# A change to a kernel

A Trainium2 kernel in raw Bass. Each change is traced through the code before it is run; then its result is given, and at the end why.

## The inputs

The reference program's inputs, by name, type and shape:

~~~text
x: float32 [8, 512, 256]
cond_256: float32 [8, 64]
L0_cond_attn_gamma_w: float32 [256, 64]
L0_cond_attn_beta_w: float32 [256, 64]
L0_cond_W_q: float32 [256, 256]
L0_cond_W_k: float32 [256, 256]
L0_cond_W_v: float32 [256, 256]
L0_cond_W_o: float32 [256, 256]
L0_cond_attn_alpha_w: float32 [256, 64]
L0_cond_ffn_gamma_w: float32 [256, 64]
L0_cond_ffn_beta_w: float32 [256, 64]
L0_cond_gate_w: float32 [1024, 256]
L0_cond_hidden_w: float32 [1024, 256]
L0_cond_out_w: float32 [256, 1024]
L0_cond_out_b: float32 [256]
L0_cond_ffn_alpha_w: float32 [256, 64]
L1_cond_weight: float32 [256]
L1_cond_bias: float32 [256]
L1_cond_lin_w: float32 [256, 64]
L1_cond_lin_b: float32 [256]
~~~

## The kernel

This version passes the check below. Parts that the changes do not touch are left out, as marked.

~~~python
from contextlib import ExitStack
import concourse.bass as bass
from concourse import mybir
F32 = mybir.dt.float32
F32R = mybir.dt.float32r
ALU = mybir.AluOpType
ACT = mybir.ActivationFunctionType
AX = mybir.AxisListType
P = 128
B = 8
T = 512
D = 256
KC = D // P
TT = T // P
NH = 16
DH = D // NH
HG = 4
NG = NH // HG
DT = 64
VW = DH + 1
HID = 4 * D
JC = HID // P
EPS_RMS = 1e-6
EPS_LN = 1e-5
SCALE = (NH / D) ** 0.5
UNITS = NG * TT
NU = B * UNITS
DS = T * NH // 2 // P
HT = T // 2
PIECES = 12
PIECE_AT = (1, 3, 4, 5, 6, 7, 8, 9, 11, 12, 16, 18)
LEAD = 6
LEAD_IN = 10
GH_AT = 28
LAG = 2
NE = 2 * B * JC
TAIL = NU - GH_AT
LAST = GH_AT + LAG + NE + 6
SCHEDULE = (("TR", 1, 1), ("FT", 1, -2), ("MT", 1, 0), ("Q", 0, 1), ("V", 0, 1), ("K", 0, 1), ("MT", 2, 0), ("WO", 0, -1),
            ("WO", 1, -1), ("FT", 0, -1), ("MT", 3, 0), ("Q", 1, 1), ("V", 1, 1), ("K", 1, 1), ("MT", 0, 1),
            ("TR", 0, 2))
PRO = [("COEF", 0, 0), ("TR", 0, 0), ("TR", 1, 0), ("Q", 0, 0), ("K", 0, 0), ("Q", 1, 0), ("K", 1, 0), ("V", 0, 0),
       ("V", 1, 0), ("COEF", 1, 0), ("TAB", 0, 0), ("MT", 0, 0), ("TR", 0, 1)]
MOVED = {("FT", 1, B - 2): NU - 3, ("FT", 1, B - 1): NU + 13, ("WO", 0, B - 1): NU + 6, ("WO", 1, B - 1): NU + 7}
MOVED_TO = {n: job for job, n in MOVED.items()}
def job_at(n):
    if n in MOVED_TO:
        return MOVED_TO[n]
    kind, i, d = SCHEDULE[n % UNITS]
    b = n // UNITS + d
    return (kind, i, b) if n >= 0 and 0 <= b < B and (kind, i, b) not in MOVED else None
MIDDLE = {0: (("TR", 1, 1),), 1: (("MT", 1, 0), ("Q", 0, 1)), 3: (("V", 0, 1),), 4: (("K", 0, 1),),
          5: (("MT", 2, 0), ("Q", 1, 1)), 7: (("WO", 0, -1),), 8: (("WO", 1, -1),), 9: (("MT", 3, 0), ("FT", 0, -1)),
          11: (("V", 1, 1),), 12: (("K", 1, 1),), 13: (("MT", 0, 1), ("FT", 1, -1)), 15: (("TR", 0, 2),)}
TURN = {GH_AT: [("K", 1, 2)], GH_AT + 1: [("MT", 0, 2)], GH_AT + 2: [("V", 1, 2)], GH_AT + 6: [("FT", 1, 0)]}
def jobs_at(n):
    if n in TURN:
        return TURN[n]
    if GH_AT <= n < NU:
        b = n // UNITS
        return [(kind, i, b + d) for kind, i, d in MIDDLE.get(n % UNITS, ()) if 0 <= b + d < B]
    return [job_at(n)] if job_at(n) else []
JOB_UNIT = {job: n for n in range(LAST) for job in jobs_at(n)}
JOBS = PRO + list(JOB_UNIT)
JOB_NO = {job: no + 1 for no, job in enumerate(JOBS)}
CH = 4
CHUNKS = TAIL // JC * JC // CH
CHUNK_AT = GH_AT + CH + 1
RING = 5
def chunk_at(n):
    c = (n - CHUNK_AT) // CH
    return c if n >= CHUNK_AT and (n - CHUNK_AT) % CH == 0 and c < CHUNKS else None
def order_at(n):
    jobs = jobs_at(n)
    chunk = [("F", chunk_at(n))] if chunk_at(n) is not None else []
    return [job for job in jobs if job[0] == "MT"] + chunk + [job for job in jobs if job[0] != "MT"]
def late_job(n):
    if GH_AT <= n < NU and n % 2 and order_at(n) and order_at(n)[-1][0] in ("Q", "FT", "TR"):
        return order_at(n)[-1]
    return None
SC = sorted([(CHUNK_AT + CH * c, 0, ("F", c)) for c in range(CHUNKS)]
            + [(GH_AT + LAG + JC * (hf + 1), 0, ("H", hf)) for hf in range(CHUNKS * CH // JC, 2 * B)]
            + [(n, 1, job) for job, n in JOB_UNIT.items() if job[0] == "WO"])
SC_NO = {what: no + 1 for no, (_, _, what) in enumerate(SC)}
def last_part(hf):
    return ("F", (hf + 1) * JC // CH - 1) if (hf + 1) * JC <= CHUNKS * CH else ("H", hf)
def build(nc, dram):
    with ExitStack() as ctx:
        def sb(name, shape, dt=F32):
            return ctx.enter_context(nc.sbuf_tensor(name, shape, dt))
        def ps(name, shape):
            return ctx.enter_context(nc.psum_tensor(name, shape, F32))
        def sem(name):
            return ctx.enter_context(nc.semaphore(name))
# ... lines 95 to 155 left out
        ps_m = ps("ps_m", [P, 2, T])
# ... lines 157 to 161 left out
        stack_d = nc.dram_tensor("stack_scratch", (2, 2, HG, P * T), F32, kind="Internal").ap()
        o_d = nc.dram_tensor("out_scratch", (2, 2, P, T), F32, kind="Internal").ap()
        tab_d = nc.dram_tensor("table_scratch", (4, B, D), F32, kind="Internal").ap()
        r_d = nc.dram_tensor("reciprocal_scratch", (2, P * DS), F32, kind="Internal").ap()
# ... lines 166 to 190 left out
        def writes(b, q):
            return 4 * b + q - 2
        def reads(b, g):
            return b - (g < 2)
        def w_first(w, k):
            return w[:, 0, 2 * P * k:2 * P * (k + 1)].rearrange("p (g i n) -> p g i n", g=2, i=2)
        def w_first_raw(k):
            return w_raw[:, k, 0:2, 0:P].rearrange("p i (g n) -> p g i n", g=2)
        def pair_of(mp):
            if mp < 2 * TT:
                return mp % TT, mp // TT
            return mp // 2, mp % 2
        def maxima_at(n):
            if n < 2:
                return range(LEAD_IN + 3 * n, LEAD_IN + 3 * n + 3)
            if n < GH_AT:
                return range(2 * (n + LEAD), 2 * (n + LEAD) + 2)
            if n < GH_AT + 2:
                first = 2 * (GH_AT + LEAD) + 3 * (n - GH_AT)
                return range(first, first + 3)
            return range(2 * (n + LEAD + 1), min(2 * (n + LEAD + 1) + 2, 2 * NU))
        turn = []
        for n in range(GH_AT):
            maxima = list(maxima_at(n))
            turn += [("S", 2 * n), ("M", maxima[0]), ("S", 2 * n + 1)] + [("M", mp) for mp in maxima[1:]]
        turn_no = {what: no for no, what in enumerate(turn)}
        def in_turn(no):
            return (ps_s, ps_m, ps_x)[no % 3]
        def score_pair(n, j):
            return in_turn(turn_no["S", 2 * n + j]) if n < GH_AT else ps_s
        def max_pair(mp):
            if mp < LEAD_IN:
                return (ps_m, ps_x)[mp % 2]
            return in_turn(turn_no["M", mp]) if mp < 2 * (GH_AT + LEAD) else ps_m
        def last_in(kind, bank):
            return max(i for no, (k, i) in enumerate(turn) if k == kind and in_turn(no) is bank)
        def gh_banks(e):
            return ps_x if e < TAIL else (ps_m, ps_x, ps_s)[(e - TAIL) % 3]
        def g_part(e):
            return gh_banks(e)[:, 0, 0:HT]
        def h_part(e):
            return gh_banks(e)[:, 1, 0:HT]
        def o_read_c(c):
            return on_lo[:, c, :].bitcast(F32)
        def qk_stage(b, q):
            if b > 0:
                return qk_hi[:], qk_lo[:]
            return (a[:, q % 2, :] for a in ((first_hi, first_lo) if q < 2 else (on_hi, on_lo)))
        def stack_direct(queue, g, j, i):
            hi, lo = (a.bitcast(F32) for a in qk_stage(0, g))
            r = 64 * i + 32 * j
            for t, src in enumerate(((hi, lo, hi), (hi, hi, lo))[i]):
                queue.dma_start((qs, ks)[i][t::4, g, j].bitcast(F32), src[r:r + 32]).then_inc(direct_in[g][j], 16)
        def first_max_rows(queue, hl):
            r = 4 * hl + 3
            queue.wait_ge((m_hi_r, m_lo_r)[hl], 1)
            queue.dma_start(qs[r:r + 65:64, 0].rearrange("s j n -> s (j n)").bitcast(F32),
                            m_hl[:, hl, :].bitcast(F32)).then_inc(m_in, 16)
        def store_last(queue, t):
            queue.wait_ge(z_last_r, 3 + t)
            queue.dma_start(dram["out"][B - 1][:, 2 + t, :], xr[:, (B - 1) % 2, 2 + t]).then_inc(out_w[1][(B - 1) % 2], 16)
        def gh_user(e):
            users = [d for d in range(e) if gh_banks(d) is gh_banks(e)]
            return users[-1] if users else None
        block = ctx.enter_context(nc.Block())
        @block.sync
        def _(sp):
# ... lines 258 to 277 left out
            def stack_write(b, q):
                i, c = q % 2, q // 2
                sp.wait_ge(qk_lo_r, 4 * b + q + 1)
                for g in (2 * c, 2 * c + 1):
                    if reads(b, g) > 0:
                        sp.wait_ge(stack_in[g], 32 * reads(b, g))
                rows = stack_d[i, c].rearrange("j (r t n) -> (j r) t n", t=4, n=T)
                hi, lo = qk_stage(b, q)
                for t, src in enumerate(((hi, lo, hi), (hi, hi, lo))[i]):
                    sp.dma_start(rows[:, t, :], src.bitcast(F32)).then_inc(scr_w, 16)
# ... lines 288 to 297 left out
            def max_rows(b, g):
                n = NG * b + g
                for hl, made in ((0, m_hi_r), (1, m_lo_r)):
                    r = 4 * hl + 3
                    sp.wait_ge(made, n + 1)
                    sp.dma_start(qs[r:r + 65:64, g].rearrange("s j n -> s (j n)").bitcast(F32),
                                 m_hl[:, hl, :].bitcast(F32)).then_inc(m_in, 16)
            def o_write(b, g):
                sp.wait_ge(o_r, NG * b + g + 1)
                if b > 0:
                    sp.wait_ge(den_in, 16 * (2 * (b - 1) + g // 2 + 1))
                    sp.wait_ge(oc_in, 16 * (2 * (b - 1) + g // 2 + 1))
                sp.dma_start(o_d[g // 2, g % 2], o_raw[:]).then_inc(o_w, 16)
            def o_read(b, c):
                k = 2 * b + c
                sp.wait_ge(o_w, 16 * (NG * b + 2 * c + 2))
                sp.wait_ge(rec_w, 16 * k)
                sp.dma_start(d_s[:], o_d[c].rearrange("g (i r) (e n) -> (g i) r e n", r=2 * DH, n=DS)[:, DH])\
                  .then_inc(den_in, 16)
                if b > 0:
                    sp.wait_ge(job_full, JOB_NO["WO", 1, b - 1])
                else:
                    sp.wait_ge(scr_w, 48 * 2)
                rows = o_d[c].rearrange("g (i k d) n -> k (g i) d n", i=HG, k=2)
                sp.dma_start(o_read_c(c), rows[0]).then_inc(oc_in, 16)
            def rec_write(b, c):
                k = 2 * b + c
                sp.wait_ge(rec_r, k + 1)
                if b > 0:
                    sp.wait_ge(rec_in, 16 * (k - 1))
                sp.dma_start(r_d[c].rearrange("(p n) -> p n", n=DS), d_s[:]).then_inc(rec_w, 16)
            def rec_read(b, c):
                k = 2 * b + c
                sp.wait_ge(rec_w, 16 * (k + 1))
                sp.wait_ge(olo_r, k)
                sp.dma_start(d_c[:], r_d[c].rearrange("(h r n) -> h r n", r=1, n=T)
                             .broadcast_to([NH // 2, DH, T])).then_inc(rec_in, 16)
# ... lines 335 to 345 left out
            def load_xa(b):
                sp.wait_ge(xhat_r, TT * b)
                sp.dma_start(xa[:], dram["x"][b]).then_inc(xa_in, 16)
            def load_xr(b, h):
                if b < 2:
                    sp.wait_ge(piece_lo, PIECES - 2 if b == 0 else PIECES)
                else:
                    sp.wait_ge(out_w[h][b % 2], 16 * (b // 2))
                sp.dma_start(xr[:, b % 2, 2 * h:2 * h + 2], dram["x"][b][:, 2 * h:2 * h + 2, :]).then_inc(xr_in[h][b % 2], 16)
            def load_tab_a(b):
                if b > 0:
                    sp.wait_ge(bias_r, 2 * b)
                sp.dma_start(tab_a[:], tab_d[0:2, b, :].partition_broadcast(P)).then_inc(tab_a_in, 16)
            def load_tab_b(b):
                if b > 0:
                    sp.wait_ge(z_r, 8 * b)
                sp.dma_start(tab_b[:], tab_d[3, b, :].partition_broadcast(P)).then_inc(tab_b_in, 16)
            def load_tab_f(b):
                if b > 0:
                    sp.wait_ge(sc_r, SC_NO[last_part(2 * b - 1)])
                sp.dma_start(tab_f[:], tab_d[2, b, :].partition_broadcast(P)).then_inc(tab_f_in, 16)
            def swap_halves(b, h):
                hf = 2 * b + h
                sp.wait_ge(n2_lo_r, 2 * (hf + 1))
                if b > 0:
                    sp.wait_ge(gh_full, JC * (hf - 1))
                for r in range(2):
                    sp.dma_start(n2_x[64 * r:64 * r + 64, h].bitcast(F32), n2[64 - 64 * r:128 - 64 * r, h].bitcast(F32))\
                      .then_inc(n2_x_in[h], 16)
            def store(b, h):
                if 2 * b + h == 2 * B - 1:
                    store_last(sp, 0)
                    return
                sp.wait_ge(z_r, 4 * (2 * b + h + 1))
                sp.dma_start(dram["out"][b][:, 2 * h:2 * h + 2, :], xr[:, b % 2, 2 * h:2 * h + 2]).then_inc(out_w[h][b % 2], 16)
# ... lines 381 to 398 left out
            def unit(n):
                b, u = n // UNITS, n % UNITS
                def at(k, d):
                    return u == k and 0 <= b + d < B
                if at(0, 0) and b > 1:
                    stack_read(b, 3)
                if at(0, -1):
                    o_write(b - 1, 3)
                if at(1, -1) and b > 1:
                    o_read(b - 1, 1)
                if at(2, -3):
                    store(b - 3, 1)
                if at(2, -2):
                    load_tab_b(b - 2)
                if late_job(n - 2) and late_job(n - 2)[:2] == ("FT", 1):
                    swap_halves(late_job(n - 2)[2], 1)
                if n > NU and job_at(n - 1) == ("FT", 1, B - 1):
                    swap_halves(B - 1, 1)
                if ("FT", 1, 0) in jobs_at(n - 1):
                    swap_halves(0, 1)
                if at(2, 0):
                    max_rows(b, 1)
                if n == UNITS + 2:
                    o_read(0, 1)
                    stack_read(1, 3)
                if at(3, -1) and b > 1:
                    rec_write(b - 1, 1)
                    rec_read(b - 1, 1)
                if at(3, -1) and b > 1:
# ... lines 428 to 444 left out
                    stack_read(b + 1, 0)
                if at(7, 1) and n >= GH_AT:
                    stack_write(b + 1, 2)
                if at(8, 1):
                    stack_read(b + 1, 1)
                if at(8, 0):
                    o_write(b, 1)
                if at(9, 0) and b > 0:
                    o_read(b, 0)
                if at(10 if n < GH_AT or n >= NU else 11, -1) and JOB_UNIT["FT", 0, b - 1] + 3 > n:
                    swap_halves(b - 1, 0)
                if at(10, 0):
                    max_rows(b, 3)
                if n == 10:
                    o_read(0, 0)
                if at(11, 0) and b > 0:
                    rec_write(b, 0)
                    rec_read(b, 0)
                if at(11, 1) and n < GH_AT:
                    stack_write(b + 1, 2)
                if at(12, -2):
                    store(b - 2, 0)
                if at(12, 0):
                    o_write(b, 2)
                if n == 13:
                    rec_write(0, 0)
                    rec_read(0, 0)
                if at(13, 0):
                    load_xr(b, 0)
                if at(13, 1):
                    stack_write(b + 1, 3)
                if at(14, 1):
                    max_rows(b + 1, 0)
                if at(14 if b > 1 else 15, 1):
                    stack_read(b + 1, 2)
                if at(15, 3):
                    load_xa(b + 3)
                if at(15, 0):
                    load_tab_a(b)
# ... lines 484 to 494 left out
        def _(pool):
# ... lines 496 to 506 left out
            def root(out, var, eps, made):
                roots[0] += 1
                pool.tensor_scalar(out, var, eps, None, ALU.add).then_inc(eps_r, 1)
                pool.wait_ge(eps_r, roots[0])
                pool.tensor_tensor(out, out, minus_half[:, 0:out.shape[1]], ALU.pow).then_inc(made, 1)
            def root1(b):
                pool.wait_ge(sq1, TT * (b + 1))
                if b > 1:
                    pool.wait_ge(xhat_r, TT * (b - 1))
                root(rstd1[:, b % 2], ss1[:, b % 2], EPS_RMS, rstd1_r)
            def n_low(b, k):
                pool.wait_ge(yn_r, 2 * b + k + 1)
                if b > 0:
                    pool.wait_ge(job_full, JOB_NO["V", 1, b - 1])
                pool.tensor_tensor(n_lo[:, k, :], y_n[:, k, :], n_hi[:, k, :].bitcast(F32), ALU.subtract)\
                    .then_inc(n_lo_r, 1)
# ... lines 523 to 530 left out
            def split_piece(w):
                pool.wait_ge(piece_in[w % 4], 32 * (w // 4 + 1) if w < 8 else 80)
                if w < 8:
                    cols = slice(T * (w % 2), T * (w % 2) + T)
                    hi, lo = gh_hi[:, w // 2, cols], gh_lo[:, w // 2, cols]
                else:
                    rows = slice(2 * (w - 8), 2 * (w - 8) + 2)
                    hi, lo = (a[:, rows].rearrange("p j n -> p (j n)") for a in (ow_hi, ow_lo))
                pool.tensor_copy(hi, piece[:, w % 4]).then_inc(piece_hi, 1)
                pool.wait_ge(piece_hi, w + 1)
                pool.tensor_tensor(lo, piece[:, w % 4], hi.bitcast(F32), ALU.subtract).then_inc(piece_lo, 1)
            def a_low(e):
                pool.wait_ge(a_hi_r, e + 1)
                if e >= RING:
                    pool.wait_ge(f_done, e - RING + 1)
                pool.tensor_tensor(a_lo[:, e % RING, :], act_y[:, e % 2, :], a_hi[:, e % RING, :].bitcast(F32), ALU.subtract)\
                    .then_inc(a_lo_r, 1)
            def o_norm(b, c):
                k = 2 * b + c
                pool.wait_ge(oc_in, 16 * (k + 1))
                pool.wait_ge(rec_in, 16 * (k + 1))
                pool.tensor_tensor(d_c[:], o_read_c(c), d_c[:], ALU.mult).then_inc(omul_r, 1)
            def o_low(b, c):
                pool.wait_ge(ohi_r, 2 * b + c + 1)
                pool.tensor_tensor(on_lo[:, c, :], d_c[:], on_hi[:, c, :].bitcast(F32), ALU.subtract).then_inc(olo_r, 1)
            def add_to_x(what):
                hf = {"F": what[1] * CH // JC, "H": what[1]}.get(what[0])
                b, h = (what[2], what[1]) if what[0] == "WO" else (hf // 2, hf % 2)
                pool.wait_ge(sc_r, SC_NO[what])
                if what[0] == "WO":
                    pool.wait_ge(xr_in[h][b % 2], 16 * (b // 2 + 1))
# ... lines 562 to 565 left out
            def root2(b, h):
                pool.wait_ge(sq2, 2 * (2 * b + h + 1))
                root(rstd2[:, h], ss2[:, h], EPS_RMS, rstd2_r)
# ... lines 569 to 577 left out
            def add_bias(b, h):
                hf = 2 * b + h
                pool.wait_ge(fx_r, 2 * (hf + 1))
                pool.wait_ge(tab_a_in, 16 * (b + 1))
                xs = xr[:, b % 2, 2 * h:2 * h + 2]
                pool.tensor_tensor(xs, xs, tab_a[:, 1:2, :].broadcast_to([P, 2, D]), ALU.add).then_inc(bias_r, 1)
            def n2_low(b, h):
                hf = 2 * b + h
                for k in range(KC):
                    pool.wait_ge(yf_r, 2 * hf + k + 1)
                    pool.tensor_tensor(n2_lo[:, h, k, :], y_f[:, k, :], n2_hi[:, h, k, :].bitcast(F32), ALU.subtract)\
                        .then_inc(n2_lo_r, 1)
            def moments(b, h):
                hf = 2 * b + h
                pool.wait_ge(mv_r, 2 * (hf + 1))
                pool.tensor_scalar(centre[:], mv[:, :, 0], -1.0, None, ALU.mult).then_inc(centre_r, 1)
                root(rstd3[:], mv[:, :, 1], EPS_LN, rstd3_r)
            def normalise(b, h):
                hf = 2 * b + h
                pool.wait_ge(centre_r, hf + 1)
                pool.wait_ge(rstd3_r, hf + 1)
                for t in range(2):
                    xs = xr[:, b % 2, 2 * h + t]
                    pool.tensor_scalar(xs, xs, centre[:, t:t + 1], rstd3[:, t:t + 1], ALU.add, ALU.mult).then_inc(z_r, 1)
            def weigh(b, h):
# ... lines 603 to 610 left out
                if hf == 2 * B - 2:
                    pool.wait_ge(a_tail_r, NE - TAIL)
                pool.tensor_tensor(xs, xs, tab_b[:].unsqueeze(1).broadcast_to([P, 2, D]), ALU.add).then_inc(z_r, 1)
            for i, made in enumerate((rstd_first_r, rstd1_r)):
# ... lines 615 to 630 left out
            def unit(n):
                b, u = n // UNITS, n % UNITS
                e = n - GH_AT - 1
                def at(k, d):
                    return u == k and 0 <= b + d < B
                if at(0, 1):
                    n_low(b + 1, 0)
                if at(1, 1):
                    n_low(b + 1, 1)
                if ("FT", 1, 0) in jobs_at(n - 1):
                    n2_low(0, 1)
                if at(5 if b == 1 else 4, -1):
                    o_norm(b - 1, 1)
                if at(10, -1) and n < GH_AT:
                    n2_low(b - 1, 0)
                if at(11, -2):
                    moments(b - 2, 0)
                    normalise(b - 2, 0)
                if at(10, 2):
                    root1(b + 2)
                if at(12, -1) and n < NU:
                    norm2(b - 1, 1)
                if at(15 if b == 0 else 13, 0):
                    o_norm(b, 0)
                if chunk_at(n - 1) is not None:
                    add_to_x(("F", chunk_at(n - 1)))
                if 0 <= e < TAIL:
                    a_low(e)
                if n in PIECE_AT:
                    split_piece(PIECE_AT.index(n))
                if late_job(n - 1) and late_job(n - 1)[0] == "FT":
                    n2_low(late_job(n - 1)[2], late_job(n - 1)[1])
                if at(1, -3) and b - 3 < B - 1:
                    moments(b - 3, 1)
                    normalise(b - 3, 1)
                    weigh(b - 3, 1)
                if at(1, 0) and b > 0:
                    v_copy(b, 3)
                if at(6 if b == 1 else 5, -1):
                    o_low(b - 1, 1)
                if at(6, -2) and n >= NU:
                    add_to_x(("H", 2 * (b - 2)))
                if at(7, -1) and n < NU:
                    add_to_x(("WO", 0, b - 1))
                if at(8, -1) and n < NU:
                    norm2(b - 1, 0)
                    add_to_x(("WO", 1, b - 1))
                if n == NU + 7:
                    root2(B - 1, 0)
# ... lines 680 to 699 left out
        def _(act):
# ... lines 701 to 705 left out
            def square(x, out, made, unread):
                squared[0] += 1
                if squared[0] > 1:
                    act.wait_ge(sq1, sum_sq[0])
                    act.wait_ge(sq2, sum_sq[1])
                act.activation(unread, x, ACT.Square, scale=1.0 / DH, accum_out=out).then_inc(made, 1)
                sum_sq[0 if made is sq1 else 1] += 1
# ... lines 713 to 723 left out
            def square2(b, h, t):
                if t == 0:
                    act.wait_ge(x_add, SC_NO["WO", h, b])
                    if b > 0:
                        act.wait_ge(rstd2_r, 2 * (b - 1) + h + 1)
                square(xr[:, b % 2, 2 * h + t], ss2[:, h, t:t + 1], sq2, junk)
            def norm2(h):
                hf = 2 * (B - 1) + h
                act.wait_ge(rstd2_r, hf + 1)
                act.wait_ge(n2_lo_r, 2 * hf)
                for t in range(2):
                    act.activation(fx[:, t, :], xr[:, (B - 1) % 2, 2 * h + t], ACT.Copy, scale=rstd2[:, h, t:t + 1])\
                       .then_inc(fx_r, 1)
# ... lines 737 to 744 left out
            def y_high(b, k, bank):
                act.wait_ge(job_full, JOB_NO["TR", k, b])
                act.activation(n_hi[:, k, :], bank, ACT.Identity, scale=coef[:, 0, k, b:b + 1], bias=coef[:, 1, k, b:b + 1])\
                    .then_inc(n_hi_r, 1)
            def qk_high(b, q, bank):
                act.wait_ge(job_full, JOB_NO["QK"[q % 2], q // 2, b])
                if b > 0:
                    act.wait_ge(scr_w, 48 * writes(b, q))
                hi, _ = qk_stage(b, q)
                act.activation(hi, bank, ACT.Copy).then_inc(qk_hi_r, 1)
            def v_evac(b, w, bank):
                act.wait_ge(job_full, JOB_NO["V", w, b])
                if b > 0:
                    act.wait_ge(v_c, NG * b)
                act.activation(v_st[:, 2 * w:2 * w + 2].rearrange("p t n -> p (t n)"), bank, ACT.Copy).then_inc(v_st_r, 1)
            def max_high(b, g, bank):
                n = NG * b + g
                act.wait_ge(job_full, JOB_NO["MT", g, b])
                if n > 0:
                    act.wait_ge(m_in, 32 * n)
                act.activation(m_hl[:, 0, :], bank[0:2 * HG * 2, 0:P], ACT.Copy, scale=-1.0).then_inc(m_hi_r, 1)
            def yf_high(b, h):
                hf = 2 * b + h
                act.wait_ge(job_full, JOB_NO["FT", h, b])
                if hf > 1:
                    act.wait_ge(gh_full, JC * (hf - 1))
# ... lines 771 to 791 left out
            def o_evac(b, g):
                n = NG * b + g
                act.wait_ge(av_done, TT * (n + 1))
                if n > 0:
                    act.wait_ge(o_w, 16 * n)
                act.activation(o_raw[:], ps_o[:], ACT.Copy).then_inc(o_r, 1)
            def o_high(b, c):
                act.wait_ge(omul_r, 2 * b + c + 1)
                if b > 0:
                    act.wait_ge(job_full, JOB_NO["WO", 1, b - 1])
                elif c == 0:
                    act.wait_ge(scr_w, 48 * 2)
                act.activation(on_hi[:, c, :], d_c[:], ACT.Copy).then_inc(ohi_r, 1)
            def tanh(e):
                act.wait_ge(gh_full, e + 1)
                if 2 <= e < TAIL + 2:
                    act.wait_ge(a_lo_r, e - 1)
                elif e >= TAIL + 2:
                    act.wait_ge(a_tail_r, e - 1 - TAIL)
                act.activation(act_y[:, e % 2, :], g_part(e), ACT.Tanh, scale=0.5).then_inc(t_r, 1)
            def a_high(e):
                act.wait_ge(y_r, e + 1)
                if e >= RING:
                    act.wait_ge(f_done, e - RING + 1)
                act.activation(a_hi[:, e % RING, :], act_y[:, e % 2, :], ACT.Copy).then_inc(a_hi_r, 1)
            def evac(job, n):
                kind, i, b = job
                if kind == "TR":
                    y_high(b, i, ps_j[:])
                elif kind in "QK":
                    qk_high(b, 2 * i + "QK".index(kind), ps_j[:])
                elif kind == "V":
                    v_evac(b, i, ps_j[:])
                elif kind == "MT":
                    max_high(b, i, ps_j)
                elif kind == "FT":
                    yf_high(b, i)
# ... lines 829 to 871 left out
                def at(k, d):
                    return u == k and 0 <= b + d < B
# ... lines 874 to 927 left out
        def _(dve):
            def w_low(n, low, high, src):
                dve.wait_ge(w_hi_r, n)
                dve.tensor_tensor(low, src, high.bitcast(F32), ALU.subtract).then_inc(w_lo_r, 1)
            def qk_low(b, q, bank):
                dve.wait_ge(qk_hi_r, 4 * b + q + 1)
                hi, lo = qk_stage(b, q)
                dve.tensor_tensor(lo, bank, hi.bitcast(F32), ALU.subtract).then_inc(qk_lo_r, 1)
            def y_copy(b, k, bank):
                dve.wait_ge(n_hi_r, 2 * b + k + 1)
                dve.tensor_scalar(y_n[:, k, :], bank, coef[:, 0, k, b:b + 1], coef[:, 1, k, b:b + 1], ALU.mult, ALU.add)\
                   .then_inc(yn_r, 1)
            def yf_copy(b, h):
                hf = 2 * b + h
                if hf == 0:
                    dve.wait_ge(coef_r, 2)
                dve.wait_ge(n2_hi_r, 2 * (hf + 1))
                for k in range(KC):
                    dve.tensor_scalar(y_f[:, k, :], ps_j[:, k * HT:(k + 1) * HT], coef[:, 2, k, b:b + 1],
                                      coef[:, 3, k, b:b + 1], ALU.mult, ALU.add).then_inc(yf_r, 1)
            def n2_low(h):
                hf = 2 * (B - 1) + h
                for k in range(KC):
                    dve.wait_ge(yf_r, 2 * hf + k + 1)
                    dve.tensor_tensor(n2_lo[:, h, k, :], y_f[:, k, :], n2_hi[:, h, k, :].bitcast(F32), ALU.subtract)\
                       .then_inc(n2_lo_r, 1)
            def add_to_x(h):
                b = B - 1
                dve.wait_ge(sc_r, SC_NO["WO", h, b])
                dve.wait_ge(xr_in[h][b % 2], 16 * (b // 2 + 1))
                xs = xr[:, b % 2, 2 * h:2 * h + 2]
                dve.tensor_tensor(xs, xs, sc[:], ALU.add).then_inc(x_add, 1)
            def max_low(b, g, bank):
                n = NG * b + g
                dve.wait_ge(m_hi_r, n + 1)
                dve.scalar_tensor_tensor(out=m_hl[:, 1, :], in0=bank[0:2 * HG * 2, 0:P], scalar=-1.0,
                                         in1=m_hl[:, 0, :].bitcast(F32), op0=ALU.mult, op1=ALU.subtract)\
                   .then_inc(m_lo_r, 1)
            def reduce_max(mp):
                n, h = pair_of(mp)
                group, qt = n // TT, n % TT
                dve.wait_ge(mx_full, mp + 1)
                if qt == 0 and h == 0 and group >= 2:
                    dve.wait_ge(job_full, JOB_NO["MT", (group - 2) % NG, (group - 2) // NG])
                dve.tensor_reduce(mx[:, group % 2, :, h, qt], max_pair(mp)[:], AX.X, ALU.max).then_inc(mx_red, 1)
            def scale(what):
                no = SC_NO[what]
                if no > 1:
                    dve.wait_ge(x_add, no - 1)
                if what[0] in "FH":
                    step = {"F": CH, "H": JC}[what[0]]
                    end = step * (what[1] + 1)
                    dve.wait_ge(f_done, end)
                    dve.wait_ge(tab_f_in, 16 * ((end - 1) // (2 * JC) + 1))
                    dve.tensor_tensor(sc[:], ps_f, tab_f[:].unsqueeze(1).broadcast_to([P, 2, D]),
                                      ALU.mult).then_inc(sc_r, 1)
                else:
                    dve.wait_ge(job_full, JOB_NO[what])
                    dve.wait_ge(tab_a_in, 16 * (what[2] + 1))
                    dve.tensor_tensor(sc[:], ps_j[:].rearrange("p (t n) -> p t n", t=2),
                                      tab_a[:, 0:1, :].broadcast_to([P, 2, D]), ALU.mult).then_inc(sc_r, 1)
            def o_recip(b, c):
                dve.wait_ge(den_in, 16 * (2 * b + c + 1))
                dve.reciprocal(d_s[:], d_s[:]).then_inc(rec_r, 1)
            def statistics(b, h):
                hf = 2 * b + h
                dve.wait_ge(x_add, SC_NO[last_part(hf)])
                if hf > 0:
                    dve.wait_ge(rstd3_r, hf)
                for t in range(2):
                    dve.bn_stats(st[:, t, :], xr[:, b % 2, 2 * h + t]).then_inc(stat_r, 1)
                for t in range(2):
                    dve.wait_ge(stat_r, 2 * hf + t + 1)
                    dve.bn_aggr(mv[:, t, :], st[:, t, :]).then_inc(mv_r, 1)
            def gate(e):
                dve.wait_ge(t_r, e + 1)
                y = act_y[:, e % 2, :]
                dve.scalar_tensor_tensor(out=y, in0=y, scalar=1.0, in1=g_part(e), op0=ALU.add, op1=ALU.mult).then_inc(s_r, 1)
                dve.wait_ge(s_r, e + 1)
                dve.tensor_tensor(y, h_part(e), y, ALU.mult).then_inc(y_r, 1)
            def a_low(e):
                dve.wait_ge(a_hi_r, e + 1)
                dve.wait_ge(f_done, e - RING + 1)
                dve.tensor_tensor(a_lo[:, e % RING, :], act_y[:, e % 2, :], a_hi[:, e % RING, :].bitcast(F32), ALU.subtract)\
                   .then_inc(a_tail_r, 1)
# ... lines 1013 to 1046 left out
            for mp in range(LEAD_IN):
                if mp == 2 * TT:
                    max_low(0, 0, ps_j)
                reduce_max(mp)
            def evac(job, n):
                kind, i, b = job
                if kind == "TR":
                    y_copy(b, i, ps_j[:])
                elif kind in "QK":
                    qk_low(b, 2 * i + "QK".index(kind), ps_j[:])
                elif kind == "MT":
                    max_low(b, i, ps_j)
                elif kind == "WO":
                    scale(job)
                    if b == B - 1:
                        add_to_x(i)
                elif kind == "FT":
                    yf_copy(b, i)
                    if n >= NU:
                        n2_low(i)
            def unit(n):
                b, u = n // UNITS, n % UNITS
                e = n - GH_AT
                def at(k, d):
                    return u == k and 0 <= b + d < B
                for m, mp in enumerate(maxima_at(n)):
                    reduce_max(mp)
                    if mp == LEAD_IN:
                        evac(("TR", 0, 1), n)
                    if m == 0 and late_job(n - 1):
                        evac(late_job(n - 1), n)
                if late_job(n - 1) and not maxima_at(n):
                    evac(late_job(n - 1), n)
                if at(6, -2) and n >= NU:
                    scale(("H", 2 * (b - 2)))
                if at(14, -2) and n >= NU:
                    scale(("H", 2 * (b - 2) + 1))
                if 0 <= e < TAIL:
                    gate(e)
                if at(10, -2):
                    statistics(b - 2, 0)
                if at(0, -3) and b - 3 < B - 1:
                    statistics(b - 3, 1)
                for what in order_at(n) if n < NU else []:
                    if what[0] == "F":
                        scale(what)
                    elif what != late_job(n):
                        evac(what, n)
                if at(3 if b == 1 else 2, -1):
                    o_recip(b - 1, 1)
                if at(12 if b == 0 else 11, 0):
                    o_recip(b, 0)
                if TAIL <= e - 1 < NE:
                    a_low(e - 1)
                if TAIL <= e < NE:
                    gate(e)
                if job_at(n) and n >= NU:
                    evac(job_at(n), n)
            for n in range(LAST):
                unit(n)
            last_norm()
        @block.tensor
        def _(pe):
            W, WO, N, O = (w_hi, w_lo), (wo_hi, wo_lo), (n_hi, n_lo), (on_hi, on_lo)
            GH, N2, OW, A = (gh_hi, gh_lo), (n2, n2_x), (ow_hi, ow_lo), (a_hi, a_lo)
            PARTS = ((0, 0), (1, 0), (0, 1))
            W_FIRST = [w[:, 0, 0:KC * 2 * P].rearrange("p (k g n) -> p k g n", k=KC, g=2) for w in (gh_hi, gh_lo)]
            def job_evacuated(job):
                kind, i, b = job[0], job[1], job[-1]
                if kind == "TR":
                    pe.wait_ge(yn_r, 2 * b + i + 1)
                elif kind in "QK":
                    pe.wait_ge(qk_lo_r, 4 * b + 2 * i + "QK".index(kind) + 1)
                elif kind == "V":
                    pe.wait_ge(v_st_r, 2 * b + i + 1)
                elif kind == "MT":
                    pe.wait_ge(m_lo_r, NG * b + i + 1)
                elif kind in ("WO", "F"):
                    pe.wait_ge(sc_r, SC_NO[job])
                elif kind == "FT":
                    pe.wait_ge(yf_r, 2 * (2 * b + i + 1))
            def split_product(out, lhs, rhs):
                steps = [(a, c, k) for k in range(KC) for a, c in PARTS]
                for n, (a, c, k) in enumerate(steps):
                    mm = pe.matmul(out, lhs(a, k), rhs(c, k), start=(n == 0), stop=(n == len(steps) - 1))
                return mm
            def transposes(b, k, bank):
                pe.wait_ge(xhat_r, TT * (b + 1))
                for t in range(TT):
                    mm = pe.transpose(bank[:, t * P:(t + 1) * P], nx[:, k, t, :], ident[:])
                mm.then_inc(job_full, 1)
            def project_qk(b, q, bank):
                i, c = q % 2, q // 2
                pe.wait_ge(n_lo_r, 2 * (b + 1))
                split_product(bank, lambda a, k: W[a][:, k, i, c * P:(c + 1) * P], lambda a, k: N[a][:, k, :])\
                    .then_inc(job_full, 1)
            def project_v(b, w, bank):
                pe.wait_ge(n_lo_r, 2 * (b + 1))
                for t in (2 * w, 2 * w + 1):
                    mm = split_product(bank[:, D * (t % 2):D * (t % 2 + 1)],
                                       lambda a, k: N[a][:, k, t * P:(t + 1) * P], lambda a, k: W[a][:, k, 2, :])
                mm.then_inc(job_full, 1)
            def project_o(b, w):
                pe.wait_ge(olo_r, 2 * (b + 1))
                for t in (2 * w, 2 * w + 1):
                    mm = split_product(ps_j[:, D * (t % 2):D * (t % 2 + 1)],
                                       lambda a, k: O[a][:, k, t * P:(t + 1) * P], lambda a, k: WO[a][:, k, :])
                mm.then_inc(job_full, 1)
            def max_transpose(b, g, bank):
                pe.wait_ge(mx_red, 2 * TT * (NG * b + g + 1))
                pe.transpose(bank[0:2 * HG * 2, 0:P], mx[:, g % 2].rearrange("p s j t -> p (s j t)"), ident[:])\
                  .then_inc(job_full, 1)
            def ffn_transposes(b, h):
                pe.wait_ge(fx_r, 2 * (2 * b + h + 1))
                for k in range(KC):
                    for t in range(2):
                        mm = pe.transpose(ps_j[:, k * HT + t * P:k * HT + (t + 1) * P], fx[:, t, k * P:(k + 1) * P], ident[:])
                mm.then_inc(job_full, 1)
            def wait_turn(kind, i):
                no = turn_no[kind, i] - 3
                if no >= 0 and turn[no][0] == "S":
                    pe.wait_ge(p_r, turn[no][1] + 1)
                elif no >= 0:
                    pe.wait_ge(mx_red, turn[no][1] + 1)
                else:
                    pe.wait_ge(mx_red, LEAD_IN + no + 1)
            def max_scores(mp):
                n, j = pair_of(mp)
                b, g, qt = n // UNITS, n // TT % NG, n % TT
                if mp == 0:
                    pe.wait_ge(row_pads, 32)
                if b == 0 and g < 2:
                    if qt == 0:
                        pe.wait_ge(direct_in[g][j], 96)
                elif qt == 0 and j == 0:
                    pe.wait_ge(stack_in[g], 32 * reads(b + 1, g))
                if 2 <= mp < LEAD_IN:
                    pe.wait_ge(mx_red, mp - 1)
                elif LEAD_IN <= mp < 2 * (GH_AT + LEAD):
                    wait_turn("M", mp)
                elif mp >= 2 * (GH_AT + LEAD):
                    pe.wait_ge(mx_red, mp)
                for s in range(2):
                    r = 64 * s
                    mm = pe.matmul(max_pair(mp)[:, s, :], qs[r:r + 64, g, j, qt * P:(qt + 1) * P], ks[r:r + 64, g, j, :],
                                   start=True, stop=True)
                mm.then_inc(mx_full, 1)
            def scores(n, j):
                b, g, kb = n // UNITS, n // TT % NG, n % TT
                if kb == 0 and j == 0:
                    pe.wait_ge(m_in, 32 * (NG * b + g + 1))
                if n + j == 0:
                    pe.wait_ge(v_st_r, 2)
                elif n < GH_AT:
                    wait_turn("S", 2 * n + j)
                elif n >= GH_AT:
                    pe.wait_ge(p_r, 2 * n + j)
                if n == GH_AT and j == 0:
                    pe.wait_ge(mx_red, last_in("M", ps_s) + 1)
                for s in range(2):
                    r = 64 * s
                    mm = pe.matmul(score_pair(n, j)[:, s, :], ks[r:r + 64, g, j, kb * P:(kb + 1) * P], qs[r:r + 64, g, j, :],
                                   start=True, stop=True)
                mm.then_inc(s_full, 1)
            def attend(n):
                group, g, kb = n // TT, n // TT % NG, n % TT
                pe.wait_ge(p_r, 2 * (n + 1))
                if kb == 0:
                    pe.wait_ge(v_c, group + (1 if g == NG - 1 else 2))
                    if group > 0:
                        pe.wait_ge(o_r, group)
                    if chunk_at(n + 1) is not None:
                        pe.wait_ge(sc_r, SC_NO["F", chunk_at(n + 1)])
                for i in range(HG):
                    at = ((g * TT + kb) * HG + i) * VW
                    mm = pe.matmul(ps_o[32 * i:32 * i + 32, :], v[:, at:at + 32], prob[:, n % 3, i, :],
                                   start=(kb == 0), stop=(kb == TT - 1), skip_group_check=True)
                mm.then_inc(av_done, 1)
            def gate_hidden(e):
                hf, j, bank = e // JC, e % JC, gh_banks(e)
                h = hf % 2
                if gh_user(e) is not None:
                    pe.wait_ge(y_r, gh_user(e) + 1)
                if j == 0:
                    pe.wait_ge(n2_lo_r, 2 * (hf + 1))
                if e == 0:
                    pe.wait_ge(piece_lo, PIECES)
                    pe.wait_ge(mx_red, 2 * (GH_AT + LEAD))
                if e == TAIL:
                    pe.wait_ge(p_r, 2 * NU)
                    pe.wait_ge(mx_red, 2 * NU)
                for m in range(12):
                    x, k, (a, c) = m // 6, m // 3 % 2, PARTS[m % 3]
                    if m == 6 and j == 0:
                        pe.wait_ge(n2_x_in[h], 32 * (hf // 2 + 1))
                    for r in range(2):
                        rows = slice(64 * r, 64 * r + 64)
                        mm = pe.matmul(bank[:, r, 0:HT], GH[a][rows, 2 * k + (r ^ x), j * P:(j + 1) * P],
                                       N2[x][rows, h, c, k, :], start=(m == 0), stop=(m == 11))
                mm.then_inc(gh_full, 1)
            def project_out(e, out, first, end):
                j = e % JC
                if e < TAIL:
                    pe.wait_ge(a_lo_r, e + 1)
                else:
                    pe.wait_ge(a_tail_r, e - TAIL + 1)
                for t in range(2):
                    for m, (a, c) in enumerate(PARTS):
                        mm = pe.matmul(out[:, t, :], A[a][:, e % RING, t * P:(t + 1) * P], OW[c][:, j, :],
                                       start=(first and m == 0 and t == 0), stop=(end and m == 2), skip_group_check=True)
                mm.then_inc(f_done, 1)
            def project_chunk(c):
                pe.wait_ge(o_r, (CHUNK_AT + CH * c) // TT)
                for e in range(CH * c, CH * c + CH):
                    project_out(e, ps_f, e == CH * c, e == CH * c + CH - 1)
            def project_tail(e):
# ... lines 1263 to 1268 left out
                project_out(e, ps_f, j == 0, j == JC - 1)
            def run(job):
                kind, i, b = job
                if kind == "TR":
# ... lines 1273 to 1290 left out
            def warm_up(times):
                for _ in range(times):
                    pe.matmul(ps_m[:, 0, 0:P], ident[:], ident[:], start=True, stop=True)
# ... lines 1294 to 1342 left out
            pe.wait_ge(consts, 7)
            last = [("TR", 0, 1)]
            def job(what):
                if what:
                    job_evacuated(last[0])
                    run(what)
                    last[0] = what
            def early_unit(n):
                maxima = maxima_at(n)
                scores(n, 0)
                max_scores(maxima[0])
                if n == 0:
                    job_evacuated(("MT", 0, 0))
                    transposes(1, 0, ps_j)
                else:
                    attend(n - 1)
                scores(n, 1)
                for mp in maxima[1:]:
                    max_scores(mp)
                job(job_at(n))
            def middle_unit(n):
                maxima = maxima_at(n)
                scores(n, 0)
                for mp in maxima[:1]:
                    max_scores(mp)
                gate_hidden(n - GH_AT)
                scores(n, 1)
                for mp in maxima[1:]:
                    max_scores(mp)
                for what in order_at(n):
                    if what[0] == "F":
                        project_chunk(what[1])
                    else:
                        job(what)
                if n % 2 == 0 and n > GH_AT:
                    attend(n - 2)
                if n % 2 == 0 or n == NU - 1:
                    attend(n - 1)
            def tail_units(n):
                e = n - GH_AT
                for d in range(2):
                    if e + d < NE:
                        gate_hidden(e + d)
                if n == NU:
                    attend(n - 1)
                job(job_at(n))
                for d in range(CHUNKS * CH if n == NU else e - 2, e):
                    if d < NE:
                        project_tail(d)
                job(job_at(n + 1))
            for n in range(GH_AT):
                early_unit(n)
# ... lines 1395 to 1398 left out
_TRANSPOSED = {
# ... lines 1400 to 1404 left out
_PLAIN = {"lin_b": "L1_cond_lin_b", "l1_w": "L1_cond_weight", "l1_b": "L1_cond_bias", "out_b": "L0_cond_out_b"}
def kernel(**inputs):
# ... lines 1407 to 1415 left out
    dram = {k[3:]: nc.dram_tensor(k, a.shape, mybir.dt.from_np(a.dtype), kind="ExternalInput").ap()
            for k, a in arrays.items()}
    dram["out"] = nc.dram_tensor("out_y", (B, P, TT, D), F32, kind="ExternalOutput").ap()
# ... lines 1419 to 1422 left out
~~~

## The check

Each version is built for the chip and then run in the instruction-level simulator with its race detector on. The run must end, and the outputs must be finite and agree with the reference within bounds. A version can fail by a data race, a semaphore race, a deadlock, NaN or inf, wrong values, a read of memory that it has not written, or a refusal by the build. The simulator fills memory that was never written with NaN and refuses most reads of bytes that still belong to an earlier tile. The race detector takes semaphore waits and drains, with what follows from them, as order. Queue order serves between TensorE's matmuls and transposes, except in the row-tile case below; on another engine it does not order a compute instruction's write after an earlier compute instruction's read, whatever the distance. It also counts as data races, when nothing orders them, two engines on one PSUM bank and 32-partition quadrant, reads included; two matmuls from different row tiles of one tiling mode into one bank and quadrant; and two Pool instructions in which different Q7 cores both read or both write the same 16 partitions, the cores being counted from each operand's start partition. A wait on an engine's compute instruction covers its earlier compute instructions. Most reads of SBUF or PSUM bytes last written under another tensor's name are refused, padding included.

## Change 1, to the kernel above

~~~diff
--- before.py
+++ after.py
@@ -49,10 +49,12 @@
     kind, i, d = SCHEDULE[n % UNITS]
     b = n // UNITS + d
     return (kind, i, b) if n >= 0 and 0 <= b < B and (kind, i, b) not in MOVED else None
-MIDDLE = {0: (("TR", 1, 1),), 1: (("MT", 1, 0), ("Q", 0, 1)), 3: (("V", 0, 1),), 4: (("K", 0, 1),),
-          5: (("MT", 2, 0), ("Q", 1, 1)), 7: (("WO", 0, -1),), 8: (("WO", 1, -1),), 9: (("MT", 3, 0), ("FT", 0, -1)),
-          11: (("V", 1, 1),), 12: (("K", 1, 1),), 13: (("MT", 0, 1), ("FT", 1, -1)), 15: (("TR", 0, 2),)}
-TURN = {GH_AT: [("K", 1, 2)], GH_AT + 1: [("MT", 0, 2)], GH_AT + 2: [("V", 1, 2)], GH_AT + 6: [("FT", 1, 0)]}
+MIDDLE = {0: (("TR", 1, 1),), 1: (("Q", 0, 1), ("MT", 1, 0)), 3: (("V", 0, 1),), 4: (("K", 0, 1),),
+          5: (("Q", 1, 1), ("MT", 2, 0)), 7: (("WO", 0, -1),), 8: (("WO", 1, -1),), 9: (("FT", 0, -1), ("MT", 3, 0)),
+          11: (("V", 1, 1),), 12: (("K", 1, 1),), 13: (("FT", 1, -1), ("MT", 0, 1)), 15: (("TR", 0, 2),)}
+TURN = {GH_AT: [("V", 1, 2)], GH_AT + 1: [("FT", 1, 0), ("MT", 0, 2)], GH_AT + 2: [("K", 1, 2)]}
+MORE = GH_AT - 4
+EARLY_MAX = 2 * (GH_AT + LEAD + 1)
 def jobs_at(n):
     if n in TURN:
         return TURN[n]
@@ -73,10 +75,10 @@
 def order_at(n):
     jobs = jobs_at(n)
     chunk = [("F", chunk_at(n))] if chunk_at(n) is not None else []
-    return [job for job in jobs if job[0] == "MT"] + chunk + [job for job in jobs if job[0] != "MT"]
+    return [job for job in jobs if job[0] != "MT"] + chunk + [job for job in jobs if job[0] == "MT"]
 def late_job(n):
-    if GH_AT <= n < NU and n % 2 and order_at(n) and order_at(n)[-1][0] in ("Q", "FT", "TR"):
-        return order_at(n)[-1]
+    if GH_AT <= n < NU and n % 2 and jobs_at(n) and jobs_at(n)[0][0] == "TR":
+        return jobs_at(n)[0]
     return None
 SC = sorted([(CHUNK_AT + CH * c, 0, ("F", c)) for c in range(CHUNKS)]
             + [(GH_AT + LAG + JC * (hf + 1), 0, ("H", hf)) for hf in range(CHUNKS * CH // JC, 2 * B)]
@@ -203,10 +205,10 @@
         def maxima_at(n):
             if n < 2:
                 return range(LEAD_IN + 3 * n, LEAD_IN + 3 * n + 3)
-            if n < GH_AT:
+            if n < MORE:
                 return range(2 * (n + LEAD), 2 * (n + LEAD) + 2)
-            if n < GH_AT + 2:
-                first = 2 * (GH_AT + LEAD) + 3 * (n - GH_AT)
+            if n < MORE + 2:
+                first = 2 * (MORE + LEAD) + 3 * (n - MORE)
                 return range(first, first + 3)
             return range(2 * (n + LEAD + 1), min(2 * (n + LEAD + 1) + 2, 2 * NU))
         turn = []
@@ -221,7 +223,7 @@
         def max_pair(mp):
             if mp < LEAD_IN:
                 return (ps_m, ps_x)[mp % 2]
-            return in_turn(turn_no["M", mp]) if mp < 2 * (GH_AT + LEAD) else ps_m
+            return in_turn(turn_no["M", mp]) if mp < EARLY_MAX else ps_m
         def last_in(kind, bank):
             return max(i for no, (k, i) in enumerate(turn) if k == kind and in_turn(no) is bank)
         def gh_banks(e):
@@ -410,12 +412,9 @@
                     store(b - 3, 1)
                 if at(2, -2):
                     load_tab_b(b - 2)
-                if late_job(n - 2) and late_job(n - 2)[:2] == ("FT", 1):
-                    swap_halves(late_job(n - 2)[2], 1)
-                if n > NU and job_at(n - 1) == ("FT", 1, B - 1):
-                    swap_halves(B - 1, 1)
-                if ("FT", 1, 0) in jobs_at(n - 1):
-                    swap_halves(0, 1)
+                for job in jobs_at(n - 1):
+                    if job[:2] == ("FT", 1):
+                        swap_halves(job[2], 1)
                 if at(2, 0):
                     max_rows(b, 1)
                 if n == UNITS + 2:
@@ -451,7 +450,7 @@
                     o_write(b, 1)
                 if at(9, 0) and b > 0:
                     o_read(b, 0)
-                if at(10 if n < GH_AT or n >= NU else 11, -1) and JOB_UNIT["FT", 0, b - 1] + 3 > n:
+                if at(10, -1):
                     swap_halves(b - 1, 0)
                 if at(10, 0):
                     max_rows(b, 3)
@@ -471,7 +470,7 @@
                     rec_read(0, 0)
                 if at(13, 0):
                     load_xr(b, 0)
-                if at(13, 1):
+                if at(15 if b == 1 else 13, 1):
                     stack_write(b + 1, 3)
                 if at(14, 1):
                     max_rows(b + 1, 0)
@@ -637,11 +636,12 @@
                     n_low(b + 1, 0)
                 if at(1, 1):
                     n_low(b + 1, 1)
-                if ("FT", 1, 0) in jobs_at(n - 1):
-                    n2_low(0, 1)
+                for job in jobs_at(n - 1) if n < NU else []:
+                    if job[:2] == ("FT", 1):
+                        n2_low(job[2], 1)
                 if at(5 if b == 1 else 4, -1):
                     o_norm(b - 1, 1)
-                if at(10, -1) and n < GH_AT:
+                if at(10, -1) and n < NU:
                     n2_low(b - 1, 0)
                 if at(11, -2):
                     moments(b - 2, 0)
@@ -658,8 +658,6 @@
                     a_low(e)
                 if n in PIECE_AT:
                     split_piece(PIECE_AT.index(n))
-                if late_job(n - 1) and late_job(n - 1)[0] == "FT":
-                    n2_low(late_job(n - 1)[2], late_job(n - 1)[1])
                 if at(1, -3) and b - 3 < B - 1:
                     moments(b - 3, 1)
                     normalise(b - 3, 1)
@@ -1075,13 +1073,15 @@
                         evac(("TR", 0, 1), n)
                     if m == 0 and late_job(n - 1):
                         evac(late_job(n - 1), n)
-                if late_job(n - 1) and not maxima_at(n):
-                    evac(late_job(n - 1), n)
+                    if m == 0 and n == GH_AT + 1:
+                        evac(("FT", 1, 0), n)
+                    if m == 0 and 0 <= e < TAIL:
+                        gate(e)
                 if at(6, -2) and n >= NU:
                     scale(("H", 2 * (b - 2)))
                 if at(14, -2) and n >= NU:
                     scale(("H", 2 * (b - 2) + 1))
-                if 0 <= e < TAIL:
+                if 0 <= e < TAIL and not maxima_at(n):
                     gate(e)
                 if at(10, -2):
                     statistics(b - 2, 0)
@@ -1090,7 +1090,7 @@
                 for what in order_at(n) if n < NU else []:
                     if what[0] == "F":
                         scale(what)
-                    elif what != late_job(n):
+                    elif what not in (late_job(n), ("FT", 1, 0)):
                         evac(what, n)
                 if at(3 if b == 1 else 2, -1):
                     o_recip(b - 1, 1)
@@ -1182,9 +1182,9 @@
                     pe.wait_ge(stack_in[g], 32 * reads(b + 1, g))
                 if 2 <= mp < LEAD_IN:
                     pe.wait_ge(mx_red, mp - 1)
-                elif LEAD_IN <= mp < 2 * (GH_AT + LEAD):
+                elif LEAD_IN <= mp < EARLY_MAX:
                     wait_turn("M", mp)
-                elif mp >= 2 * (GH_AT + LEAD):
+                elif mp >= EARLY_MAX:
                     pe.wait_ge(mx_red, mp)
                 for s in range(2):
                     r = 64 * s
@@ -1231,7 +1231,7 @@
                     pe.wait_ge(n2_lo_r, 2 * (hf + 1))
                 if e == 0:
                     pe.wait_ge(piece_lo, PIECES)
-                    pe.wait_ge(mx_red, 2 * (GH_AT + LEAD))
+                    pe.wait_ge(mx_red, EARLY_MAX)
                 if e == TAIL:
                     pe.wait_ge(p_r, 2 * NU)
                     pe.wait_ge(mx_red, 2 * NU)
@@ -1367,12 +1367,14 @@
                     max_scores(mp)
                 gate_hidden(n - GH_AT)
                 scores(n, 1)
+                if n == GH_AT + 1:
+                    job(("FT", 1, 0))
                 for mp in maxima[1:]:
                     max_scores(mp)
                 for what in order_at(n):
                     if what[0] == "F":
                         project_chunk(what[1])
-                    else:
+                    elif what != ("FT", 1, 0):
                         job(what)
                 if n % 2 == 0 and n > GH_AT:
                     attend(n - 2)
~~~

### Trace

1. Hunks in order.
- `MIDDLE`, `TURN`: Q/FT now precede MT. V(1,2) goes to unit 28, FT(1,0) to 29, K(1,2) to 30. `MORE`=24 and `EARLY_MAX`=70 are new.
- `order_at`: others, chunk, MT. `late_job`: TR only.
- `maxima_at`, `max_pair`: the three-maximum units become 24 and 25; bank rotation holds below 70.
- Sync: `swap_halves` conditions; `stack_write(2,3)` moves to unit 31.
- Pool: `n2_low` placement.
- DVE: `gate` after the first reduction; FT(1,0) evacuated in unit 29 before `gate(1)`; Q/FT no longer late.
- PE: `EARLY_MAX` in waits; FT(1,0) issued after `scores(29,1)`.

2. Do the maxima still cover every index once? Units 0 and 1 give 10..15. Unit 2 gives 16,17, and unit 23 gives 58,59. Unit 24 gives 60,61,62 and unit 25 gives 63,64,65. Unit 26 gives `2 * (n + LEAD + 1)` = 66,67; unit 27 gives 68,69; unit 28 gives 70,71; unit 120 ends at 255; unit 121 is empty. `turn` covers n<28, thus mp through 69, matching `EARLY_MAX`. No index lacks an entry in `turn_no`.

3. Banks at the hand-over. `scores(28,0)` goes to ps_s after `p_r` 56 and the last maximum in ps_s. Max 70 goes to ps_m after `mx_red` 70, and every earlier score has been consumed by `p_r` 56. `gate_hidden(0)` writes ps_x after `mx_red` 70, so all 70 reductions (0..69) are complete. It does not need 71, and max 70 lies in ps_m. These banks are ordered.

4. Reuse of `mx`, and stack data. Pair 64 opens group 8, now at unit 25. `reduce_max` waits for MT(2,1), issued at unit 22 (SCHEDULE slot 6). Pair 72 opens group 9 at unit 29 and waits for MT(3,1), unit 26. For qs/ks, `pe.wait_ge(stack_in[g], 32 * reads(b + 1, g))` asks 64 for group 8. That read depends on Q(0,2), unit 19, and K(0,2), unit 21, so moving one unit earlier only lengthens a wait. The body of `stack_read` is left out.

5. MT counts. MT(0,2) at unit 29 needs `mx_red` 72; pair 71 is reduced in unit 28. MT(1,b) at 16b+1 needs 32b+16, and index 32b+15 falls in unit 16b. MT(0,b+1) at 16b+13 needs 32b+40, index 32b+39 in unit 16b+12. The reordering never makes MT wait on a later reduction.

6. Does the V/K swap break n_lo? `n_low(3,0)` waits only for V(1,2), and K(1,2) now follows V. It would race, unless another wait reaches K. `pe` issues TR(0,3) at unit 31, after K at 30; `y_high` waits for TR(0,3); `y_copy` waits for `n_hi_r`; `n_low` waits `yn_r` 7. TensorE matmuls complete in program order, as the Trainium skill states, so K has read n_hi and n_lo by then. n_hi itself is overwritten only after TR(0,3).

7. K(1,2) staging: `qk_high` waits 48*9, where `writes(2,3)` = 9 counts two writes of batch 0, four of batch 1 and three of batch 2. `stack_write(2,2)` is at sync unit 27. `stack_write(2,3)` at 31 stands above `stack_read(2,2)`, also 31 for b=1. Pair 80, group 10, is used at unit 33. `max_rows(2,0)` at sync 30 needs MT(0,2), which does not need K's write. No cycle there.

8. FT(1,0) at 29: `fx_r` 4 comes from Pool `norm2(0,1)` at unit 28. Is y_f free, since `yf_copy` has no wait on `n2_lo_r`? `gate_hidden(0)` at unit 28 waited `n2_lo_r` 2 before FT on PE, and `yf_copy` follows FT through `n2_hi_r`. In general FT(1,b) at 16b+29 follows the first gate of half 2b at 16b+28; FT(0,b) at 16b+25 follows that of half 2b-1 at 16b+20. Ordered for all middle halves.

9. Swaps and low halves, once each? FT(1,0): Pool and sync unit 30. FT(1,6): unit 126. FT(1,7): job 141, sync 142, DVE low part; Pool's `if n < NU` excludes it. FT(0,b): `at(10, -1)`, with Pool stopping at NU. Half 1 is swapped before `gate_hidden(8)` at unit 36 needs it.

10. Numbering: JOB_NO follows `jobs_at`, giving FT then MT at 29 and Q then MT elsewhere; PE issues the same order. Chunks fall at n%4=1, while WO falls at slots 7 and 8, so no unit has both and SC order is kept.

11. Does `gate` between reductions deadlock? Unit 28: PE issues max 70, `gate_hidden(0)`, scores, max 71, which waits only for reduction 70. Unit 37: `tanh(9)` needs `a_lo_r` 8; `a_low(7)` needs `f_done` 3, given by the chunk at 33. Chunk 1 follows Q on PE and does not wait for Q's own evacuation. `gate` is issued once: in the loop while maxima exist, afterwards for units 121 to 127.

12. FT(1,0) on DVE precedes `gate(1)`. If ScalarE ran `a_high(1)` before `yf_high(0,1)`, a cycle would form: `a_high` waits `y_r` 2, `yf_copy` waits `n2_hi_r` 4. Likewise, MT now follows the chunk on PE while `project_chunk` waits `o_r`; an `o_evac` placed after MT's evacuation would stall. ScalarE's unit is left out, so neither order is shown. Pool and DVE handle `a_low` one unit behind the gate, which suggests `a_high` also lags, but that is no proof.

13. Bank conflict on ps_j: FT waits `v_st_r` 6, MT waits `yf_r` 4, K waits `m_lo_r` 9. DVE reads after ScalarE's semaphore each time. `v_evac(2,1)` needs `v_c` 8, reached by `v_copy(1,3)` at unit 17.

14. Weighing: no printed line yields a race or wrong count. The riskiest new access is K(1,2) reading n_lo after V, closed by `act.wait_ge(job_full, JOB_NO["TR", k, b])`. The remaining danger is a deadlock through the unseen ScalarE order at unit 29 or 33. The forecast is a pass.

Verdict before the run: it passes the check (chance of passing: 69 in 100).

### Result

The version passed the check. It also gave the right result on a Trainium2 chip.

## Why change 1 passed

A near version deadlocked:

~~~text
DeadlockException: Deadlock detected!
simulate(): machine quiescent with 6 timeline(s) still parked — deadlock:
  Core 0: DVE waits for ACT, ACT waits for PE, PE waits for DVE.
  Core 0: DVE is stuck at I-4750 (TensorTensor, kernel.py:933): qk_hi_r (Sem136) is 12 and must be >= 13. ACT I-2683 (Activation, kernel.py:752) would add 1, but comes 1 instruction after I-2682, where ACT is stuck; 19 more instructions would add to it.
  Core 0: ACT is stuck at I-2682 (EventSemaphore, just before kernel.py:752): job_full (Sem167) is 43 and must be >= 44. PE I-7340 (Matmult, kernel.py:1157) would add 1, but comes 1 instruction after I-7339, where PE is stuck; 87 more instructions would add to it.
[cut]
~~~

From that version to this one:

~~~diff
--- before.py
+++ after.py
@@ -50,7 +50,7 @@
     b = n // UNITS + d
     return (kind, i, b) if n >= 0 and 0 <= b < B and (kind, i, b) not in MOVED else None
-MIDDLE = {0: (("TR", 1, 1),), 1: (("MT", 1, 0), ("Q", 0, 1)), 3: (("V", 0, 1),), 4: (("K", 0, 1),),
-          5: (("MT", 2, 0), ("Q", 1, 1)), 7: (("WO", 0, -1),), 8: (("WO", 1, -1),), 9: (("MT", 3, 0), ("FT", 0, -1)),
-          11: (("V", 1, 1),), 12: (("K", 1, 1),), 13: (("MT", 0, 1), ("FT", 1, -1)), 15: (("TR", 0, 2),)}
+MIDDLE = {0: (("TR", 1, 1),), 1: (("Q", 0, 1), ("MT", 1, 0)), 3: (("V", 0, 1),), 4: (("K", 0, 1),),
+          5: (("Q", 1, 1), ("MT", 2, 0)), 7: (("WO", 0, -1),), 8: (("WO", 1, -1),), 9: (("FT", 0, -1), ("MT", 3, 0)),
+          11: (("V", 1, 1),), 12: (("K", 1, 1),), 13: (("FT", 1, -1), ("MT", 0, 1)), 15: (("TR", 0, 2),)}
 TURN = {GH_AT: [("V", 1, 2)], GH_AT + 1: [("FT", 1, 0), ("MT", 0, 2)], GH_AT + 2: [("K", 1, 2)]}
 MORE = GH_AT - 4
~~~

`JOB_NO` is numbered from `jobs_at`, while `middle_unit` issues in `order_at` order. The new `order_at` puts "MT" last, so a unit holding two jobs must list "MT" last in `MIDDLE` too. The new line `1: (("Q", 0, 1), ("MT", 1, 0))` does so. The kernel before the change put "MT" first in both places.

The near version kept the old `MIDDLE` order. The first unit where that matters is 33: unit 29 is set by `TURN`, already FT then MT. `PRO` gives 13 jobs, units 0 to 27 bring the total to 36, and units 28 to 32 bring it to 42. MT(1,2) is then numbered 43 and Q(0,3) 44, but TensorE issues Q first, so its increment makes `job_full` 43. `qk_high` waits for 44. TensorE adds the 44th only with MT, and before it `job_evacuated` waits for `qk_lo_r` 13. DVE needs `qk_hi_r` 13, which ScalarE would give. The message shows these values: `qk_hi_r` 12 of 13, `job_full` 43 of 44. That the TensorE wait is the one on `qk_lo_r` is likely; the printed text does not name it.

In this version Q is 43 and MT 44, so the wait is met by Q itself. The deciding rule comes from the code: a wait for a count needs increments in numbering order.

The trace in hindsight. The forecast was right. Step 10 decided it: `JOB_NO` follows `jobs_at`, and TensorE issues in the same order. One phrase there is false: "Q then MT elsewhere"; slots 9 and 13 give FT then MT. The conclusion stands, since `order_at` also puts FT before MT. The other counts recompute correctly. Step 12 left ScalarE's unit order open, and steps 4 and 13 touch the left-out `stack_read` and `v_copy`. The run settles in the simulator that neither the unit 29 nor the unit 33 stall of step 12 occurs, and the chip run gave the right result. Step 14 named the n_lo access as riskiest and did not return to the numbering.

To carry over. When a change reorders jobs whose completions are awaited by count, recompute each job's number from the list that defines it and compare it with issue order in every unit that holds two jobs.
